# PSUM placement of the gated-norm sums of squares and the expert products in the SSM tail

A Trainium2 kernel in raw Bass, reviewed for correctness before it was run.

## The reference

~~~python
import numpy as np
import jax
import jax.numpy as jnp
def _softmax(x, axis=-1):
    return jax.nn.softmax(x, axis=axis)
def _gelu(x):
    return jax.nn.gelu(x, approximate=True)
def _silu(x):
    return jax.nn.silu(x)
def _sigmoid(x):
    return jax.nn.sigmoid(x)
def _layernorm(x, axis=-1, eps=1e-05):
    m = jnp.mean(x, axis=axis, keepdims=True)
    v = jnp.var(x, axis=axis, keepdims=True)
    return (x - m) / jnp.sqrt(v + eps)
def _scatter_add(tgt, idx, src, axis=0):
    return tgt.at[idx].add(src)
def _segment_sum(src, seg, n):
    return jax.ops.segment_sum(src, seg, n)
kernel_name = 'mk_seq_preln_d2_jaxref_r8_cd940a'
def setup_inputs(seed: int=0):
    np.random.seed(seed)
    _w = jnp.asarray
    def _L0_attn_setup():
        import jax, jax.numpy as jnp
        import numpy as np
        B, S, HID = (2, 512, 512)
        H, HKV, D = (32, 8, 128)
        G = H // HKV
        EPS = 1e-06
        def _reference_tuple_inner(hidden_states, Wq, bq, Wk, bk, Wv, bv, Wo, M, z):
            b, s, _ = hidden_states.shape
            q = (hidden_states @ Wq.T + bq).reshape(b, s, H, D)
            k = (hidden_states @ Wk.T + bk).reshape(b, s, HKV, D)
            v = (hidden_states @ Wv.T + bv).reshape(b, s, HKV, D)
            sig_q = jax.nn.elu(q) + 1.0
            sig_k = jax.nn.elu(k) + 1.0
            q_sel = sig_q[:, :, ::G, :]
            num = jnp.einsum('bshd,hde->bshe', q_sel, M)
            den = jnp.einsum('bshd,hd->bsh', q_sel, z)[..., None] + EPS
            retrieved = num / den
            out_heads = jnp.repeat(retrieved, G, axis=2)
            output = out_heads.reshape(b, s, H * D) @ Wo.T
            M_new = M + jnp.einsum('bshd,bshe->hde', sig_k, v)
            z_new = z + sig_k.sum(axis=(0, 1))
            return (output, M_new, z_new)
        key = jax.random.key(seed)
        ks = jax.random.split(key, 10)
        s = 0.02
        return {'hidden_states': jax.random.normal(ks[0], (B, S, HID), jnp.float32), 'Wq': jax.random.normal(ks[1], (H * D, HID), jnp.float32) * s, 'bq': jnp.zeros((H * D,), jnp.float32), 'Wk': jax.random.normal(ks[2], (HKV * D, HID), jnp.float32) * s, 'bk': jnp.zeros((HKV * D,), jnp.float32), 'Wv': jax.random.normal(ks[3], (HKV * D, HID), jnp.float32) * s, 'bv': jnp.zeros((HKV * D,), jnp.float32), 'Wo': jax.random.normal(ks[4], (HID, H * D), jnp.float32) * s, 'M': jax.random.normal(ks[5], (HKV, D, D), jnp.float32), 'z': jax.random.uniform(ks[6], (HKV, D), jnp.float32) * 100.0 + 1.0}
    _L0_attn_in = _L0_attn_setup()
    def _L0_ffn_setup():
        import jax, jax.numpy as jnp
        import numpy as np
        R = 16
        NUM_EXPERTS = 8
        TOP_K = 2
        LORA_ALPHA = 32
        SCALING = LORA_ALPHA / R
        key = jax.random.key(seed)
        ks = jax.random.split(key, 6)
        d_in, d_out = (512, 512)
        x = jax.random.normal(ks[0], (4, 256, d_in), dtype=jnp.float32)
        W_base = jax.random.normal(ks[1], (d_out, d_in), dtype=jnp.float32) * 0.02
        b_base = jax.random.normal(ks[2], (d_out,), dtype=jnp.float32) * 0.02
        W_router = jax.random.normal(ks[3], (NUM_EXPERTS, d_in), dtype=jnp.float32) * 0.01
        A = jax.random.normal(ks[4], (NUM_EXPERTS, R, d_in), dtype=jnp.float32) * 0.02
        B = jax.random.normal(ks[5], (NUM_EXPERTS, d_out, R), dtype=jnp.float32) * 0.02
        return {'x': x, 'W_base': W_base, 'b_base': b_base, 'W_router': W_router, 'A': A, 'B': B}
    _L0_ffn_in = _L0_ffn_setup()
    def _L1_attn_setup():
        import jax, jax.numpy as jnp
        import numpy as np
        H = 128
        P = 64
        G = 8
        N = 128
        CS = 128
        K = 4
        DIM = 512
        INTER = H * P
        CONV_DIM = INTER + 2 * G * N
        EPS = 1e-05
        def segment_sum(x):
            T = x.shape[-1]
            x = jnp.repeat(x[..., None], T, axis=-1)
            x = jnp.where(jnp.tril(jnp.ones((T, T), dtype=bool), -1), x, 0.0)
            s = jnp.cumsum(x, axis=-2)
            return jnp.where(jnp.tril(jnp.ones((T, T), dtype=bool), 0), s, -jnp.inf)
        key = jax.random.key(seed)
        ks = jax.random.split(key, 8)
        Bz, L = (1, 256)
        return {'hidden_states': jax.random.normal(ks[0], (Bz, L, DIM), jnp.float32), 'in_proj_w': jax.random.normal(ks[1], (INTER + CONV_DIM + H, DIM), jnp.float32) * 0.02, 'conv_w': jax.random.normal(ks[2], (CONV_DIM, 1, K), jnp.float32) * 0.2, 'conv_b': jnp.zeros((CONV_DIM,), jnp.float32), 'dt_bias': jnp.log(jnp.exp(jnp.linspace(0.001, 0.1, H)) - 1.0).astype(jnp.float32), 'A_log': jnp.log(jax.random.uniform(ks[3], (H,), jnp.float32, 1.0, 16.0)), 'D': jnp.ones((H,), jnp.float32), 'norm_w': jnp.ones((INTER,), jnp.float32), 'out_proj_w': jax.random.normal(ks[4], (DIM, INTER), jnp.float32) * 0.02}
    _L1_attn_in = _L1_attn_setup()
    def _L1_ffn_setup():
        import jax, jax.numpy as jnp
        import numpy as np
        NUM_EXPERTS = 4
        HIDDEN = 512
        RANK = 8
        ALPHA = 8.0
        SCALE = ALPHA / RANK
        key = jax.random.key(seed)
        ks = jax.random.split(key, 6)
        B, T, H, E, R = (4, 512, HIDDEN, NUM_EXPERTS, RANK)
        x = jax.random.normal(ks[0], (B, T, H), dtype=jnp.float32)
        W_up = jax.random.normal(ks[1], (H, H), dtype=jnp.float32) / np.sqrt(H)
        gate_w = jax.random.normal(ks[2], (E, H), dtype=jnp.float32) / np.sqrt(H)
        expert_bias = jnp.zeros((E,), dtype=jnp.float32)
        lora_A = jax.random.normal(ks[3], (E, R, H), dtype=jnp.float32) / np.sqrt(H)
        lora_B = jax.random.normal(ks[4], (E, H, R), dtype=jnp.float32) * 0.01
        return {'x': x, 'W_up': W_up, 'gate_w': gate_w, 'expert_bias': expert_bias, 'lora_A': lora_A, 'lora_B': lora_B}
    _L1_ffn_in = _L1_ffn_setup()
    _d = {'L0_attn_hidden_states': _L0_attn_in['hidden_states'], 'L0_attn_Wq': _L0_attn_in['Wq'], 'L0_attn_bq': _L0_attn_in['bq'], 'L0_attn_Wk': _L0_attn_in['Wk'], 'L0_attn_bk': _L0_attn_in['bk'], 'L0_attn_Wv': _L0_attn_in['Wv'], 'L0_attn_bv': _L0_attn_in['bv'], 'L0_attn_Wo': _L0_attn_in['Wo'], 'L0_attn_M': _L0_attn_in['M'], 'L0_attn_z': _L0_attn_in['z'], 'L0_ffn_W_base': _L0_ffn_in['W_base'], 'L0_ffn_b_base': _L0_ffn_in['b_base'], 'L0_ffn_W_router': _L0_ffn_in['W_router'], 'L0_ffn_A': _L0_ffn_in['A'], 'L0_ffn_B': _L0_ffn_in['B'], 'L1_attn_in_proj_w': _L1_attn_in['in_proj_w'], 'L1_attn_conv_w': _L1_attn_in['conv_w'], 'L1_attn_conv_b': _L1_attn_in['conv_b'], 'L1_attn_dt_bias': _L1_attn_in['dt_bias'], 'L1_attn_A_log': _L1_attn_in['A_log'], 'L1_attn_D': _L1_attn_in['D'], 'L1_attn_norm_w': _L1_attn_in['norm_w'], 'L1_attn_out_proj_w': _L1_attn_in['out_proj_w'], 'L1_ffn_W_up': _L1_ffn_in['W_up'], 'L1_ffn_gate_w': _L1_ffn_in['gate_w'], 'L1_ffn_expert_bias': _L1_ffn_in['expert_bias'], 'L1_ffn_lora_A': _L1_ffn_in['lora_A'], 'L1_ffn_lora_B': _L1_ffn_in['lora_B']}
    _x0 = _d['L0_attn_hidden_states']
    _d['L0_attn_hidden_states'] = jax.random.normal(jax.random.fold_in(jax.random.key(seed), 1), (4, 256, 512), dtype=_x0.dtype)
    del _x0
    return _d
def reference(L0_attn_hidden_states, L0_attn_Wq, L0_attn_bq, L0_attn_Wk, L0_attn_bk, L0_attn_Wv, L0_attn_bv, L0_attn_Wo, L0_attn_M, L0_attn_z, L0_ffn_W_base, L0_ffn_b_base, L0_ffn_W_router, L0_ffn_A, L0_ffn_B, L1_attn_in_proj_w, L1_attn_conv_w, L1_attn_conv_b, L1_attn_dt_bias, L1_attn_A_log, L1_attn_D, L1_attn_norm_w, L1_attn_out_proj_w, L1_ffn_W_up, L1_ffn_gate_w, L1_ffn_expert_bias, L1_ffn_lora_A, L1_ffn_lora_B):
    def _L0_attn_ref(hidden_states, Wq, bq, Wk, bk, Wv, bv, Wo, M, z):
        import jax, jax.numpy as jnp
        import numpy as np
        B, S, HID = (2, 512, 512)
        H, HKV, D = (32, 8, 128)
        G = H // HKV
        EPS = 1e-06
        def _reference_tuple_inner(hidden_states, Wq, bq, Wk, bk, Wv, bv, Wo, M, z):
            b, s, _ = hidden_states.shape
            q = (hidden_states @ Wq.T + bq).reshape(b, s, H, D)
            k = (hidden_states @ Wk.T + bk).reshape(b, s, HKV, D)
            v = (hidden_states @ Wv.T + bv).reshape(b, s, HKV, D)
            sig_q = jax.nn.elu(q) + 1.0
            sig_k = jax.nn.elu(k) + 1.0
            q_sel = sig_q[:, :, ::G, :]
            num = jnp.einsum('bshd,hde->bshe', q_sel, M)
            den = jnp.einsum('bshd,hd->bsh', q_sel, z)[..., None] + EPS
            retrieved = num / den
            out_heads = jnp.repeat(retrieved, G, axis=2)
            output = out_heads.reshape(b, s, H * D) @ Wo.T
            M_new = M + jnp.einsum('bshd,bshe->hde', sig_k, v)
            z_new = z + sig_k.sum(axis=(0, 1))
            return (output, M_new, z_new)
        return _reference_tuple_inner(hidden_states, Wq, bq, Wk, bk, Wv, bv, Wo, M, z)[0]
    def _L0_ffn_ref(x, W_base, b_base, W_router, A, B):
        import jax, jax.numpy as jnp
        import numpy as np
        R = 16
        NUM_EXPERTS = 8
        TOP_K = 2
        LORA_ALPHA = 32
        SCALING = LORA_ALPHA / R
        orig_shape = x.shape
        d_in = x.shape[-1]
        x_flat = x.reshape(-1, d_in)
        logits = x_flat @ W_router.T
        probs = jax.nn.softmax(logits, axis=-1)
        topk_probs, topk_idx = jax.lax.top_k(probs, TOP_K)
        topk_probs = topk_probs / jnp.sum(topk_probs, axis=-1, keepdims=True)
        onehot = jax.nn.one_hot(topk_idx, NUM_EXPERTS, dtype=x.dtype)
        combine = jnp.einsum('nk,nke->ne', topk_probs, onehot)
        h = jnp.einsum('nd,erd->ner', x_flat, A)
        hw = h * combine[:, :, None]
        expert_out = jnp.einsum('ner,eor->no', hw, B) * SCALING
        base_out = x_flat @ W_base.T + b_base
        out = base_out + expert_out
        return out.reshape(*orig_shape[:-1], W_base.shape[0])
    def _L1_attn_ref(hidden_states, in_proj_w, conv_w, conv_b, dt_bias, A_log, D, norm_w, out_proj_w):
        import jax, jax.numpy as jnp
        import numpy as np
        H = 128
        P = 64
        G = 8
        N = 128
        CS = 128
        K = 4
        DIM = 512
        INTER = H * P
        CONV_DIM = INTER + 2 * G * N
        EPS = 1e-05
        def segment_sum(x):
            T = x.shape[-1]
            x = jnp.repeat(x[..., None], T, axis=-1)
            x = jnp.where(jnp.tril(jnp.ones((T, T), dtype=bool), -1), x, 0.0)
            s = jnp.cumsum(x, axis=-2)
            return jnp.where(jnp.tril(jnp.ones((T, T), dtype=bool), 0), s, -jnp.inf)
        Bz, L, _ = hidden_states.shape
        proj = hidden_states @ in_proj_w.T
        gate = proj[..., :INTER]
        hBC = proj[..., INTER:INTER + CONV_DIM]
        dt = proj[..., INTER + CONV_DIM:]
        xc = jnp.transpose(hBC, (0, 2, 1))
        xc = jax.lax.conv_general_dilated(xc, conv_w, (1,), [(K - 1, 0)], dimension_numbers=('NCH', 'OIH', 'NCH'), feature_group_count=CONV_DIM) + conv_b[None, :, None]
        hBC = jax.nn.silu(jnp.transpose(xc, (0, 2, 1)))
        x = hBC[..., :INTER].reshape(Bz, L, H, P)
        Bm = hBC[..., INTER:INTER + G * N].reshape(Bz, L, G, N)
        Cm = hBC[..., INTER + G * N:].reshape(Bz, L, G, N)
        Bm = jnp.repeat(Bm, H // G, axis=2)
        Cm = jnp.repeat(Cm, H // G, axis=2)
        dt = jax.nn.softplus(dt + dt_bias)
        A = -jnp.exp(A_log)
        D_residual = D[None, None, :, None] * x
        A_dt = A[None, None, :] * dt
        x_dt = x * dt[..., None]
        Cn = L // CS
        Ac = jnp.transpose(A_dt.reshape(Bz, Cn, CS, H), (0, 3, 1, 2))
        xch = x_dt.reshape(Bz, Cn, CS, H, P)
        Bch = Bm.reshape(Bz, Cn, CS, H, N)
        Cch = Cm.reshape(Bz, Cn, CS, H, N)
        A_cumsum = jnp.cumsum(Ac, axis=-1)
        Lmat = jnp.exp(segment_sum(Ac))
        Gm = jnp.einsum('bclhn,bcshn->bclsh', Cch, Bch)
        M = Gm * jnp.transpose(Lmat, (0, 2, 3, 4, 1))
        Y_diag = jnp.einsum('bclsh,bcshp->bclhp', M, xch)
        decay_states = jnp.exp(A_cumsum[..., -1:] - A_cumsum)
        B_decay = Bch * jnp.transpose(decay_states, (0, 2, 3, 1))[..., None]
        states = jnp.einsum('bclhn,bclhp->bchpn', B_decay, xch)
        states_cat = jnp.concatenate([jnp.zeros_like(states[:, :1]), states], axis=1)
        A_last = jnp.pad(A_cumsum[..., -1], ((0, 0), (0, 0), (1, 0)))
        decay_chunk = jnp.exp(segment_sum(A_last))
        new_states = jnp.einsum('bhij,bjhpn->bihpn', decay_chunk, states_cat)
        states = new_states[:, :-1]
        state_decay = jnp.transpose(jnp.exp(A_cumsum), (0, 2, 3, 1))
        Y_off = jnp.einsum('bclhn,bchpn->bclhp', Cch, states) * state_decay[..., None]
        y = (Y_diag + Y_off).reshape(Bz, L, H, P) + D_residual
        y = y.reshape(Bz, L, INTER)
        var = jnp.mean(jnp.square(y), axis=-1, keepdims=True)
        y = y * jax.lax.rsqrt(var + EPS) * norm_w
        y = y * jax.nn.silu(gate)
        return y @ out_proj_w.T
    def _L1_ffn_ref(x, W_up, gate_w, expert_bias, lora_A, lora_B):
        import jax, jax.numpy as jnp
        import numpy as np
        NUM_EXPERTS = 4
        HIDDEN = 512
        RANK = 8
        ALPHA = 8.0
        SCALE = ALPHA / RANK
        B, T, H = x.shape
        E = gate_w.shape[0]
        x_flat = x.reshape(-1, H)
        logits = x_flat @ gate_w.T + expert_bias
        top1 = jnp.argmax(logits, axis=-1)
        one_hot = jax.nn.one_hot(top1, E, dtype=x_flat.dtype)
        base_out = jnp.einsum('bth,oh->bto', x, W_up)
        z = jnp.einsum('nh,erh->ner', x_flat, lora_A)
        d = jnp.einsum('ner,ehr->neh', z, lora_B) * SCALE
        delta = jnp.einsum('neh,ne->nh', d, one_hot)
        return base_out + delta.reshape(B, T, H)
    x = L0_attn_hidden_states
    x = x + _L0_attn_ref(_layernorm(x, axis=-1), L0_attn_Wq, L0_attn_bq, L0_attn_Wk, L0_attn_bk, L0_attn_Wv, L0_attn_bv, L0_attn_Wo, L0_attn_M, L0_attn_z)
    x = x + _L0_ffn_ref(_layernorm(x, axis=-1), L0_ffn_W_base, L0_ffn_b_base, L0_ffn_W_router, L0_ffn_A, L0_ffn_B)
    x = x + _L1_attn_ref(_layernorm(x, axis=-1), L1_attn_in_proj_w, L1_attn_conv_w, L1_attn_conv_b, L1_attn_dt_bias, L1_attn_A_log, L1_attn_D, L1_attn_norm_w, L1_attn_out_proj_w)
    x = x + _L1_ffn_ref(_layernorm(x, axis=-1), L1_ffn_W_up, L1_ffn_gate_w, L1_ffn_expert_bias, L1_ffn_lora_A, L1_ffn_lora_B)
    return x
_drawn_inputs = setup_inputs
def setup_inputs(seed=0):
    import zlib
    import numpy as np
    out = dict(_drawn_inputs(seed))
    spreads = {'L0_attn_bq': (0.0, 0.8),
     'L0_attn_bk': (0.0, 0.1),
     'L0_attn_bv': (0.0, 0.1),
     'L1_attn_conv_b': (0.0, 0.1),
     'L1_attn_D': (1.0, 0.2),
     'L1_attn_norm_w': (1.0, 0.2),
     'L1_ffn_expert_bias': (0.0, 0.8)}
    factors = {'L0_attn_Wq': 8.0,
     'L0_attn_Wo': 8.0,
     'L0_attn_M': 8.0,
     'L0_attn_z': 8.0,
     'L0_ffn_b_base': 3.627,
     'L1_attn_dt_bias': 8.0,
     'L1_attn_A_log': 8.0,
     'L1_ffn_gate_w': 4.503,
     'L1_ffn_lora_A': 3.982,
     'L1_ffn_lora_B': 3.945}
    for name, (base, spread) in spreads.items():
        noise = np.random.default_rng([zlib.crc32(name.encode()), seed]).standard_normal(out[name].shape)
        drawn = base * np.exp(spread * noise) if base else spread * noise
        out[name] = jnp.asarray(drawn.astype(out[name].dtype))
    for name, factor in factors.items():
        out[name] = (out[name] * factor).astype(out[name].dtype)
    return out
~~~

## The kernel before

This version failed with a data race:

~~~text
PsumBankConflict: PSUM bank conflict (core 0): PE WRITE(bank) and the earlier DVE READ(bank) both use PSUM bank 2, partitions 0-31, and nothing orders them: the earlier instruction is DVE instruction #1796 and engine PE is only synchronized with DVE instructions through #1795. Two engines may not access one 2048-byte PSUM bank within the same 32-partition quadrant at the same time, reads included and whether or not their bytes overlap (here partitions 0-127 on DVE and 0-127 on PE): the bank is one single-ported RAM per partition and the hardware does not arbitrate. On trn2 the NEFF runs to completion and NRT reports TRAINIUM_NC_ERROR_TYPE_PSUM_COLLISION (NRT_EXEC_COMPLETED_WITH_ERR, code 1004), a colliding read can return corrupted data and a colliding Activation or DVE write is mostly dropped; measured for every pairing of a PE write, an Activation read or write and a DVE read or write in one block, clean across quadrants and across banks. Order the two with a semaphore wait, or put them on different banks. (neuron-cc's scheduler fences such pairs, in a pass concourse does not run; Tile serializes the accesses to each PSUM bank.)
[cut]
~~~

Parts that the change does not touch are left out, as marked.

~~~python
import concourse.bass as bass
import numpy as np
from concourse import mybir
from contextlib import ExitStack
F32 = mybir.dt.float32
F32R = mybir.dt.float32r
ALU = mybir.AluOpType
ACT = mybir.ActivationFunctionType
AX = mybir.AxisListType
P = 128
TOKENS, DIM = 1024, 512
NT = TOKENS // P
KT = DIM // P
HALF = 512
SEQS, CHUNKS = 4, 2
LN_EPS = 1e-5
AH, AG = 8, 4
DEN_EPS = 1e-6
SH, SP_, SG = 128, 64, 8
GH = SH // SG
UH = GH // 2
CT = UH * SP_ // P
INTER = SH * SP_
CONV_TILES = 2 + 2 * CT
PROJ_TILES = 2 + 4 * CT
TAPS = 4
PAR = CONV_TILES * (TAPS + 1) + 2 * 2 * CT
SSM_EPS = 1e-5
AW = 256
UNITS = SG * 2
UNIT = 2 * NT * UH + SEQS * UH
STEPS = 2 * NT
ORDER = [14, 10, 11, 15, 12, 13, 16, 17, 6, 0, 1, 7, 2, 3, 4, 5, 8, 9]
LEAD = 8
W_BUFS, WO_BUFS, ROW_BUFS = 3, CT, 4
def f(ap):
    return ap.bitcast(F32)
def taken(nc, sems, name):
    sems.append(nc.alloc_semaphore(name))
    return sems[-1]
def mixer_kernel(nc, x_in, wq, bq, wo, mt, z, ffn0, ffn1, w_in, w_dt, par, dt_bias, a_log, w_out, out):
    sems = []
    with ExitStack() as ctx:
        def sb(name, shape, dt=F32):
            return ctx.enter_context(nc.sbuf_tensor(name, shape, dt))
        x_saved = nc.dram_tensor("x_saved", (P, NT, DIM), F32, kind="Internal").ap()
        ncs_dram = nc.dram_tensor("ncs_rows", (NT, SH, P), F32, kind="Internal").ap()
        ecs_dram = nc.dram_tensor("ecs_rows", (SH, SEQS * P), F32, kind="Internal").ap()
        units_dram = nc.dram_tensor("units", (UNITS, P, UNIT), F32, kind="Internal").ap()
        bank = ctx.enter_context(nc.psum_tensor("bank", [P, 8, HALF], F32))
# ... lines 51 to 67 left out
class Norm:
    def __init__(self, nc, ctx, sems, tag, x, ident, bank, xn=None):
        self.x, self.ident, self.bank = x, ident, bank
        def sb(name, shape, dt=F32):
            return ctx.enter_context(nc.sbuf_tensor(f"{tag}_{name}", shape, dt))
# ... lines 73 to 137 left out
def norm_tensor(nc, pe, n, after=None):
    for t in range(NT):
# ... lines 140 to 142 left out
        for k in range(KT):
            last = nc.tensor.transpose(n.bank[:, t % 2, k * P:(k + 1) * P], n.xn[:, t % 2, k * P:(k + 1) * P],
                                       n.ident[:])
        last.then_inc(n.turned, 1)
        if after:
            after(t)
def three_pass(nc, out, ah, al, bh, bl, first, last):
    nc.tensor.matmul(out, ah, bh, start=first, stop=False)
    nc.tensor.matmul(out, ah, bl, start=False, stop=False)
    return nc.tensor.matmul(out, al, bh, start=False, stop=last)
def attention_block(nc, sems, x, xh, xl, ident, bank, x_in, wq, bq, wo, mt, z, next_weights, next_norm):
    with ExitStack() as ctx:
        def sb(name, shape, dt=F32):
            return ctx.enter_context(nc.sbuf_tensor("a_" + name, shape, dt))
# ... lines 157 to 200 left out
        with nc.Block() as block:
# ... lines 202 to 284 left out
            def _(dve):
# ... lines 286 to 326 left out
                next_norm.statistics(nc, NT - 1)
            @block.tensor
            def _(pe):
                pe.wait_ge(ident_ready, 1)
# ... lines 331 to 333 left out
                for i in range(AH + 2):
# ... lines 335 to 356 left out
                    if 1 <= i <= AH:
                        h = i - 1
                        pe.wait_ge(wo_summed, h + 1)
                        if h >= 1:
                            pe.wait_ge(mo_ready, h)
                        nc.tensor.matmul(bank[:, 4, :], mt_sb[:, h, :], wo_sum[:, h % 2, :],
                                         start=True, stop=True).then_inc(mo_done, 1)
                        pe.wait_ge(s_ready, h + 1)
                        for t in range(NT):
                            col = (h % 2) * NT + t
                            last = nc.tensor.matmul(bank[:, 5, col:col + 1], s[:, h % 2, t * P:(t + 1) * P],
                                                    z_sb[:, h:h + 1], start=True, stop=True)
                        last.then_inc(den_done, 1)
class ExpertWeights:
    def __init__(self, nc, ctx, sems, tag, w_base, w_a, w_router, w_b, bias, experts, rank):
        self.nc, self.sources = nc, (w_base, w_a, w_router, w_b, bias)
        self.experts, self.ER = experts, experts * rank
        def sb(name, shape, dt=F32):
            return ctx.enter_context(nc.sbuf_tensor(f"{tag}_{name}", shape, dt))
        self.base = [sb("wb_raw", [P, KT, DIM]), sb("wb_h", [P, KT, DIM], F32R), sb("wb_l", [P, KT, DIM], F32R)]
        self.a = [sb("wa_raw", [P, KT, AW]), sb("wa_h", [P, KT, AW], F32R), sb("wa_l", [P, KT, AW], F32R)]
        self.b = [sb("b_raw", [self.ER, DIM]), sb("b_h", [self.ER, DIM], F32R), sb("b_l", [self.ER, DIM], F32R)]
        self.bias = sb("bias", [P, bias.shape[-1]])
# ... lines 380 to 402 left out
def experts_block(nc, sems, tag, x, xh, xl, ident, bank, w, n, *, experts, rank, top2, scaling, split_low=False,
                  next_norm=None, out=None, finished=()):
    ER = experts * rank
    wa_h, wa_l, wb_h, wb_l, b_h, b_l, bias_sb = *w.a[1:], *w.base[1:], *w.b[1:], w.bias
    with ExitStack() as ctx:
        def sb(name, shape, dt=F32):
            return ctx.enter_context(nc.sbuf_tensor(f"{tag}_{name}", shape, dt))
# ... lines 410 to 433 left out
        with nc.Block() as block:
# ... lines 435 to 469 left out
            def _(dve):
# ... lines 471 to 525 left out
                for t in range(NT):
                    dve.wait_ge(out_done, t + 1)
                    nc.vector.tensor_tensor(x[:, t, :], x[:, t, :], bank[:, 4 + t % 4, :], ALU.add).then_inc(added, 1)
                    if next_norm:
                        dve.wait_ge(added, t + 1)
                        next_norm.statistics(nc, t)
            @block.tensor
            def _(pe):
                def base(t):
# ... lines 535 to 541 left out
                def products(t):
# ... lines 543 to 547 left out
                    for k in range(KT):
                        last = three_pass(nc, bank[:, 2 + t % 2, 0:AW], xh[:, k, tok], xl[:, k, tok],
                                          wa_h[:, k, :], wa_l[:, k, :], k == 0, k == KT - 1)
                    last.then_inc(a_done, 1)
# ... lines 552 to 557 left out
                for hf in range(2):
                    pe.wait_ge(hw_ready, (hf + 1) * NT // 2)
                    for q in range(NT // 2):
                        last = nc.tensor.transpose(bank[0:ER, hf, q * P:(q + 1) * P], hw[:, hf * NT // 2 + q, :],
                                                   ident[:])
                    last.then_inc(hw_turned, 1)
# ... lines 564 to 576 left out
def ssm_block(nc, ctx, sems, n, x_saved, ident, bank, acc, xh, xl, xdt, w_bufs, w_in, w_dt, par, dt_bias, a_log, w_out,
              ncs_dram, ecs_dram, units_dram, ffn, out):
    def sb(name, shape, dt=F32):
        return ctx.enter_context(nc.sbuf_tensor("m_" + name, shape, dt))
    def sem(name):
        return taken(nc, sems, ("m_" + name))
    CW = UH * P
    XW = UH * SP_
    CONV_PAR = CONV_TILES * (TAPS + 1)
# ... lines 586 to 598 left out
    ysq = sb("ysq", [P, CT, P])
    sq_acc = sb("sq_acc", [P, NT, P])
    ones = sb("ones", [P, 1])
    zg = sb("zg", [P, CT, P])
    z_l = sb("z_l", [P, 2, CT, P], F32R)
# ... lines 604 to 617 left out
    with ExitStack() as earlier:
        xc = earlier.enter_context(nc.sbuf_tensor("m_xc", [P, 2, CT, TOKENS], F32))
        gate = earlier.enter_context(nc.sbuf_tensor("m_gate", [P, 2, CT, TOKENS], F32))
# ... lines 621 to 628 left out
    E_N, E_RANK = 4, 8
    ER = E_N * E_RANK
    xs = xc[:, 0, :, :].rearrange("p c t -> p (c t)").rearrange("p (t d) -> p t d", t=NT)
    def weight_parts(flat):
        wa = flat[:, 0:KT * AW].rearrange("p (k c) -> p k c", k=KT)
        wb = flat[:, KT * AW:KT * (AW + DIM)].rearrange("p (k c) -> p k c", k=KT)
        return wa, wb, flat[0:ER, KT * (AW + DIM):KT * (AW + DIM) + DIM]
    wa_raw, wb_raw, b_raw = weight_parts(gate[:, 0, :, :].rearrange("p c t -> p (c t)"))
    wa_h, wb_h, b_h = weight_parts(xh[:].rearrange("p k t -> p (k t)"))
# ... lines 638 to 651 left out
    bias_sb = small_part(E_N)
    csmall = small_part(6 * NT).rearrange("p (i t) -> p i t", i=6)
    dt_loaded = sem("dt_loaded")
    bias_loaded = sem("bias_loaded")
# ... lines 656 to 727 left out
    ssum_done = sem("ssum_done")
    cvar_ready = sem("cvar_ready")
    csd_ready = sem("csd_ready")
    crs_ready = sem("crs_ready")
# ... lines 732 to 740 left out
    a_read = sem("a_read")
    hw_ready = sem("hw_ready")
    hw_turned = sem("hw_turned")
    hwt_hi = sem("hwt_hi")
    hwt_ready = sem("hwt_ready")
    lora_done = sem("lora_done")
    added = sem("added")
    stored = sem("stored")
    TILES = PROJ_TILES
    is_conv = [j < 2 + CT or 2 + 2 * CT <= j < 2 + 3 * CT for j in ORDER]
    conv_index = {n: sum(is_conv[:n]) for n in range(TILES) if is_conv[n]}
    gate_index = {n: n - sum(is_conv[:n]) for n in range(TILES) if not is_conv[n]}
    CONVS, GATES = len(conv_index), len(gate_index)
    LEAD_CONVS, LEAD_GATES = sum(is_conv[:LEAD]), LEAD - sum(is_conv[:LEAD])
    C_TILE = ORDER.index(1)
    PROJECTED = [[n] for n in range(10)] + [[10, 11], [12], [13, 14], [15], [16], [17]]
    EARLY = [[-1]] + [[n] for n in range(10)] + [[11], [12], [14], [15], [16]]
    LATE = [[]] * 10 + [[10], [], [13], [], [], []]
    X_LAST = {0: 15, 1: 5}
    def at(g, s):
        return g * STEPS + (s + 1 + STEPS)
    def pair(g, s):
        return g * (STEPS // 2) + (s // 2 + 1 + STEPS // 2)
    def tile_at(g, m):
        return g * TILES + (m + 1 + TILES)
    def conv_at(g, m):
        return g * CONVS + ((m // TILES) * CONVS + conv_index[m % TILES] + 1 + CONVS)
    def gate_at(g, m):
        return g * GATES + ((m // TILES) * GATES + gate_index[m % TILES] + 1 + GATES)
    def wo_at(g, half, k):
        return g * (2 * CT) + (half * CT + k + 1)
    def own(kind):
        return kind != "lead"
    def ahead(kind, s):
        return kind != "last" if s >= STEPS else kind != "lead"
    def behind(kind, s):
        return kind != "lead" and (s >= 0 or kind != "first")
    def has_tile(kind, m):
        return kind != "last" if m >= LEAD else kind != "lead"
    def place(m):
        j = ORDER[m % TILES]
        if j < 2:
            return gate[:, 0, 2 + j, :]
        half, j = (0, j - 2) if j < 2 + 2 * CT else (1, j - 2 - 2 * CT)
        return xc[:, half, j, :] if j < CT else gate[:, half, j - CT, :]
    def conv_par(m):
        j = ORDER[m % TILES]
        return (j if j < 2 + CT else j - CT) * (TAPS + 1)
    def both(m):
        return bank[:, 2 * (m % 2):2 * (m % 2) + 2, :]
    def spread(values):
        return values.unsqueeze(2).to_broadcast([P, UH, SP_])
    LAST = SG - 1
    HT = NT // 2
    SSUM_AT = AW
    def turn_bank(t):
        return t % 2 if t < HT else (t + 1) % 2
    def run(step, prepare):
        for s in range(NT, STEPS):
            prepare(s)
            step(-1, s, "lead")
        for g in range(SG):
            kind = "first" if g == 0 else "last" if g == SG - 1 else "middle"
            for s in range(STEPS):
                step(g, s, kind)
    with nc.Block() as block:
        @block.sync
        def _(sp):
            for counted in (clamped, decay_ready, mt_ready, x_turned, xdt_ready, diag_done, y_ready, sq_ready,
                            sq_summed, z_ready, zh_ready, zl_ready, out_done, acc_added):
                sp.sem_inc(counted, STEPS)
            for counted in (xdd_ready, off_done, off_ready):
                sp.sem_inc(counted, STEPS // 2)
            for counted in (first_tap, conv_done, silu_done):
                sp.sem_inc(counted, LEAD_CONVS)
            sp.sem_inc(gate_done, LEAD_GATES)
            sp.sem_inc(proj_done, LEAD)
            sp.sem_inc(w_hi, LEAD)
            sp.sem_inc(w_split, LEAD)
            sp.sem_inc(w_loaded[0], 16)
            sp.sem_inc(w_loaded[1], 16)
            def load_tile(g, m):
                n = m % TILES
                src = w_in[g + (m // TILES + (1 if n >= LEAD else 0)), ORDER[n]]
                sp.dma_start(w_raw[:, m % W_BUFS, :, :], src).then_inc(w_loaded[m % W_BUFS], 16)
            def load_rows(g, s):
                g, s = g + s // STEPS, s % STEPS
                src = ncs_units[g, s // NT, s % NT].rearrange("h s -> (h s)")
                sp.dma_start(mt[:, s % ROW_BUFS, :, :].rearrange("p h s -> p (h s)"),
                             src.unsqueeze(0).to_broadcast([P, CW])).then_inc(rows_loaded[s % ROW_BUFS], 16)
            def load_e(g, s):
                g, s = g + s // STEPS, s % STEPS
                b, slot = s % NT // CHUNKS, s // 2 % 2
                for part in range(2):
                    sp.dma_start(e[part * SP_:(part + 1) * SP_, slot, :, :],
                                 ecs_units[g, s // NT, part, :, b].unsqueeze(0).to_broadcast([SP_, CT, P])
                                 ).then_inc(e_loaded[slot], 16)
            def load_unit(g, half):
                sp.dma_start(unit[:, half, :], unit_parts[g, half]).then_inc(unit_loaded[half], 16)
            def load_wo(g, half, k):
                sp.dma_start(wo_raw[:, k % WO_BUFS, :], w_out[g, half * CT + k]).then_inc(wo_loaded[k % WO_BUFS], 16)
            def load_experts():
                sp.wait_ge(z_ready, at(LAST, NT - 1))
                sp.wait_ge(w_split, tile_at(LAST, LEAD - 1))
                sp.dma_start(wa_raw[:, :, 0:ER], w_a).then_inc(ew_loaded, 16)
                sp.dma_start(wa_raw[:, :, ER:ER + E_N], w_router).then_inc(ew_loaded, 16)
                sp.dma_start(wb_raw, w_base).then_inc(ew_loaded, 16)
                sp.dma_start(b_raw, w_b).then_inc(ew_loaded, 16)
                sp.dma_start(bias_sb, e_bias.to_broadcast([P, E_N])).then_inc(ew_loaded, 16)
            def load_residual():
                sp.wait_ge(x_stored, 16)
                sp.wait_ge(z_ready, at(LAST, NT - 1))
                for hf in range(2):
                    tiles = slice(hf * HT, (hf + 1) * HT)
                    sp.dma_start(xs[:, tiles, :], x_saved[:, tiles, :]).then_inc(xs_loaded[hf], 16)
            sp.dma_start(dt_raw, w_dt.rearrange("p k h -> p (k h)")).then_inc(dt_loaded, 16)
            for m in range(LEAD, LEAD + W_BUFS):
# ... lines 858 to 915 left out
        def _(pool):
            nc.gpsimd.memset(ones[:], 1.0)
            nc.gpsimd.memset(causal[:], 1.0).then_inc(pool_built, 1)
            pool.wait_ge(pool_built, 1)
            nc.gpsimd.affine_select(out=causal[:], in_=causal[:], compare_op=ALU.is_ge, fill=0.0, base=0,
                                    pattern=[[1, P]], channel_multiplier=-1).then_inc(pool_built, 1)
            nc.gpsimd.memset(ones_row, 1.0).then_inc(ones_ready, 1)
            nc.gpsimd.memset(sq_acc[:], 0.0).then_inc(sq_zeroed, 1)
            pool.wait_ge(sq_zeroed, 1)
            pool.wait_ge(dt_hi, 1)
# ... lines 926 to 948 left out
            def step(g, s, kind):
# ... lines 950 to 953 left out
                if own(kind):
# ... lines 955 to 960 left out
                    pool.wait_ge(sq_pair, g * STEPS + (s + 1))
                    nc.gpsimd.tensor_tensor(sq_acc[:, t, :], sq_acc[:, t, :], ysq[:, 0, :],
                                            ALU.add).then_inc(sq_first, 1)
                    pool.wait_ge(sq_first, g * STEPS + (s + 1))
                    nc.gpsimd.tensor_tensor(sq_acc[:, t, :], sq_acc[:, t, :], ysq[:, 1, :],
                                            ALU.add).then_inc(sq_summed, 1)
                if s % 2 == 1 and ahead(kind, s + 1):
                    to_chunk_end(g, s + 1)
                if kind == "last" and s == NT:
                    pool.wait_ge(z_ready, at(LAST, NT - 1))
                    nc.gpsimd.memset(wa_raw[:, :, ER + E_N:AW], 0.0).then_inc(ew_padded, 1)
                    pool.wait_ge(w_split, tile_at(LAST, LEAD - 1))
                    for expert in range(E_N):
# ... lines 974 to 998 left out
        def _(act):
# ... lines 1000 to 1067 left out
            def step(g, s, kind):
# ... lines 1069 to 1113 left out
                if kind == "last" and s == STEPS - 2:
                    act.wait_ge(crs_ready, 1)
                    for t in range(HT):
                        nc.scalar.activation(acc[:, t, :], acc[:, t, :], ACT.Identity,
                                             scale=csmall[:, 5, t:t + 1]).then_inc(scaled, 1)
            def root_of_sums(hf):
                act.wait_ge(cvar_ready, hf + 1)
                tiles = slice(hf * HT, (hf + 1) * HT)
                nc.scalar.activation(csmall[:, 1, tiles], csmall[:, 0, tiles], ACT.Sqrt).then_inc(csd_ready, 1)
            def root_of_variance(hf):
                act.wait_ge(nvar_ready, hf + 1)
                tiles = slice(hf * HT, (hf + 1) * HT)
                nc.scalar.activation(n.small[:, 1, tiles], n.small[:, 0, tiles], ACT.Sqrt).then_inc(nsd_ready, 1)
            def high(t):
                act.wait_ge(xn_turned, t + 1)
# ... lines 1129 to 1160 left out
        def _(dve):
# ... lines 1162 to 1278 left out
                    dve.wait_ge(cb_last_done, g + 2)
                    cb_evict(1)
                if ahead(kind, s + 1) and s != STEPS - 1:
                    times_dt(g, s + 1)
                if own(kind) and t == 1:
                    for k in range(CT):
                        wo_low(g, half, k)
                for m in EARLY[s]:
                    if has_tile(kind, m) and is_conv[m % TILES]:
                        taps(g, m)
                if s == STEPS - 2 and kind != "last":
                    dve.wait_ge(cb_first_done, g + 2)
                    cb_evict(0)
                if own(kind):
                    if s % 2 == 1:
                        dve.wait_ge(off_done, pair(g, s))
                        dve.wait_ge(e_loaded[s // 2 % 2], (g * 4 + (s // 4 + 1)) * 32)
                        off = e[:, s // 2 % 2, :, :]
                        nc.vector.tensor_tensor(off, bank[:, 5, :].rearrange("p (c l) -> p c l", c=CT), off,
                                                ALU.mult).then_inc(off_ready, 1)
                    dve.wait_ge(diag_done, at(g, s))
                    dve.wait_ge(ecs_stored, 16)
                    dve.wait_ge(sq_ready, at(g, s - 1))
                    dve.wait_ge(z_ready, at(g, s - 1))
                    for ct in range(CT):
                        d = half * CT + ct
                        last = nc.vector.scalar_tensor_tensor(
                            out=y[:, ct, :], in0=xc[:, half, ct, t * P:(t + 1) * P], scalar=par_dn[:, d:d + 1],
                            in1=bank[:, 4, ct * P:(ct + 1) * P], op0=ALU.mult, op1=ALU.add)
                    if s % 2 == 1:
                        last.then_inc(dx_added, 1)
                        dve.wait_ge(dx_added, g * (STEPS // 2) + (s // 2 + 1))
                        dve.wait_ge(off_ready, pair(g, s))
                        last = nc.vector.tensor_tensor(y[:], y[:], off, ALU.add)
                    last.then_inc(y_ready, 1)
                    dve.wait_ge(y_ready, at(g, s))
                    dve.wait_ge(zl_ready, at(g, s - 1))
                    if t == 0:
                        dve.wait_ge(gate_done, gate_at(g, half * LEAD - 1))
                    nc.vector.tensor_tensor(zg[:], y[:], gate[:, half, :, t * P:(t + 1) * P],
                                            ALU.mult).then_inc(z_ready, 1)
                if ahead(kind, s + 2):
                    mask(g, s + 2)
                if kind == "last" and s == STEPS - 3:
                    sums_to_scale(0)
                if s == STEPS - 1 and kind != "last":
                    times_dt(g, s + 1)
                for m in LATE[s]:
                    if has_tile(kind, m):
                        taps(g, m)
            def variance_of_sums(hf):
                tiles = slice(hf * HT, (hf + 1) * HT)
                dve.wait_ge(ssum_done, hf + 1)
                dve.wait_ge(w_split, tile_at(LAST, LEAD - 1))
                nc.vector.tensor_scalar(csmall[:, 0, tiles], bank[:, 2, SSUM_AT:][:, tiles], 1.0 / INTER, SSM_EPS,
                                        ALU.mult, ALU.add).then_inc(cvar_ready, 1)
            def sums_to_scale(hf):
                tiles = slice(hf * HT, (hf + 1) * HT)
                rsqrt_vector(nc, dve, link, csmall[:, :, tiles], csd_ready, hf + 1)
                dve.sem_inc(crs_ready, 1)
            def statistics(t):
                dve.wait_ge(combined, t + 1)
                return n.statistics(nc, t)
            def variance(hf, last):
                link(last)
                for t in range(hf * HT, (hf + 1) * HT):
                    last = nc.vector.bn_aggr(n.mv[:, t, :], n.stats[:, t, :])
                link(last)
                tiles = slice(hf * HT, (hf + 1) * HT)
                nc.vector.tensor_scalar(n.small[:, 0, tiles], n.mv[:, tiles, 1], LN_EPS, None,
                                        ALU.add).then_inc(nvar_ready, 1)
            def variance_to_scale(hf):
                tiles = slice(hf * HT, (hf + 1) * HT)
                rsqrt_vector(nc, dve, link, n.small[:, :, tiles], nsd_ready, hf + 1)
                link(nc.vector.scalar_tensor_tensor(out=n.small[:, 4, tiles], in0=n.mv[:, tiles, 0], scalar=-1.0,
                                                    in1=n.small[:, 5, tiles], op0=ALU.mult, op1=ALU.mult))
            def normalise(t):
                if t >= HT:
                    dve.wait_ge(xn_turned, t - HT + 1)
                nc.vector.tensor_scalar(xn[:, t % HT, :], acc[:, t, :], n.small[:, 5, t:t + 1], n.small[:, 4, t:t + 1],
                                        ALU.mult, ALU.add).then_inc(xn_ready, 1)
            def low(t):
                dve.wait_ge(xn_hi, t + 1)
                dve.wait_ge(ew_lo, min(t + 1, 7))
                nc.vector.tensor_tensor(xel[:, t, :, :], bank[:, turn_bank(t), :].rearrange("p (k c) -> p k c", k=KT),
                                        f(xeh[:, t, :, :]), ALU.subtract).then_inc(xn_lo, 1)
            def combine(t):
                dve.wait_ge(xs_loaded[1], 16)
                dve.wait_ge(acc_added, at(LAST, NT + t))
                nc.vector.scalar_tensor_tensor(out=acc[:, t, :], in0=acc[:, t, :], scalar=csmall[:, 5, t:t + 1],
                                               in1=xs[:, t, :], op0=ALU.mult, op1=ALU.add).then_inc(combined, 1)
            def choose(hf):
                tiles = slice(hf * HT, (hf + 1) * HT)
                ranks = rank_of.unsqueeze(1).to_broadcast([P, HT, E_N])
                p, marked, onehot = (sel[:, i, tiles, :] for i in range(3))
                dve.wait_ge(a_read, (hf + 1) * HT)
                dve.wait_ge(rank_ready, 1)
                dve.wait_ge(ew_loaded, 80)
                link(nc.vector.tensor_tensor(p, hl[:, tiles, ER:ER + E_N],
                                             bias_sb.unsqueeze(1).to_broadcast([P, HT, E_N]), ALU.add))
                link(nc.vector.tensor_reduce(best[:, 0, tiles], p, AX.X, ALU.max))
                link(nc.vector.tensor_tensor(marked, p, best[:, 0, tiles].unsqueeze(2).to_broadcast([P, HT, E_N]),
                                             ALU.is_equal))
                link(nc.vector.tensor_tensor(marked, marked, ranks, ALU.mult))
                link(nc.vector.tensor_reduce(best[:, 1, tiles], marked, AX.X, ALU.max))
                link(nc.vector.tensor_tensor(onehot, ranks, best[:, 1, tiles].unsqueeze(2).to_broadcast([P, HT, E_N]),
                                             ALU.is_equal))
                for t in range(hf * HT, (hf + 1) * HT):
                    nc.vector.tensor_tensor(hw[:, t, :].rearrange("p (e r) -> p e r", e=E_N),
# ... lines 1388 to 1430 left out
            for t in range(HT, NT):
                add_experts(t)
        @block.tensor
        def _(pe):
            def project(g, m, hf):
# ... lines 1436 to 1445 left out
            def turn(g, s):
# ... lines 1447 to 1451 left out
                for ct in range(CT):
                    last = nc.tensor.transpose(bank[:, 6, ct * P:(ct + 1) * P], xc[:, half, ct, t * P:(t + 1) * P],
                                               ident[:])
                last.then_inc(x_turned, 1)
            def diag(g, s):
# ... lines 1457 to 1459 left out
                for h in range(UH):
                    row = (h % 2) * SP_
                    last = nc.tensor.matmul(bank[row:row + SP_, 4, (h // 2) * P:(h // 2 + 1) * P],
                                            xdt[:, s % 2, h * SP_:(h + 1) * SP_], mt[:, s % ROW_BUFS, h, :],
                                            start=True, stop=True)
                last.then_inc(diag_done, 1)
            def across(g, s):
# ... lines 1467 to 1469 left out
                for ct in range(CT):
                    last = nc.tensor.matmul(bank[:, 5, ct * P:(ct + 1) * P], xdd[:, ct * P:(ct + 1) * P],
                                            cb_across[:, s % NT // CHUNKS, :], start=True, stop=True)
                last.then_inc(off_done, 1)
# ... lines 1474 to 1495 left out
            def prepare(s):
# ... lines 1497 to 1499 left out
                if s == 13:
                    pe.wait_ge(dt_ready, 1)
                    pe.wait_ge(positive_ready, 1)
                    for t in range(NT):
                        last = nc.tensor.transpose(bank[:, 4 + t // 4, (t % 4) * P:(t % 4 + 1) * P],
                                                   dt_cm[:, t * P:(t + 1) * P], ident[:])
                    last.then_inc(dt_turned, 1)
                    pe.wait_ge(exps_ready, 1)
                    for t in range(NT):
                        nc.tensor.transpose(bank[:, 6 + t // 4, (t % 4) * P:(t % 4 + 1) * P], ncs[:, t * P:(t + 1) * P],
                                            ident[:])
                    pe.wait_ge(packed_ready, 1)
                    for b in range(SEQS):
                        last = nc.tensor.transpose(bank[:, 4, b * P:(b + 1) * P], end[:, b, :], ident[:])
                    last.then_inc(rest_turned, 1)
                if s == 14:
                    pe.wait_ge(packed_ready, 3)
            def within(part):
                for i in range(CT):
                    cols = slice((part * CT + i) * P, (part * CT + i + 1) * P)
                    last = nc.tensor.matmul(bank[:, 5, i * P:(i + 1) * P], b_cm[:, cols], c_cm[:, cols],
                                            start=True, stop=True)
                return last
            def step(g, s, kind):
                if ahead(kind, s + 1) and s != STEPS - 1:
                    turn(g, s + 1)
                if own(kind):
                    diag(g, s)
                if s == STEPS - 2 and kind != "last":
                    pe.wait_ge(silu_done, conv_at(g, C_TILE))
                    pe.wait_ge(off_ready, pair(g, s - 1))
                    within(0).then_inc(cb_first_done, 1)
                if own(kind) and s % 2 == 1 and s != STEPS - 1:
                    across(g, s)
                todo = [m for m in PROJECTED[s] if has_tile(kind, m)]
                if s == STEPS - 1:
                    for m in todo:
                        project(g, m, 0)
                    if kind != "last":
                        pe.wait_ge(cb_ready, g * 2 + 4)
                    if own(kind):
                        across(g, s)
                    for m in todo:
                        project(g, m, 1)
                    if kind != "last":
                        pe.wait_ge(cb_across_ready, g + 2)
                        turn(g, s + 1)
                else:
                    for m in todo[:1]:
                        project(g, m, 0)
                        project(g, m, 1)
                if behind(kind, s - 1):
                    add_up(g, s - 1)
                if kind == "last" and s == STEPS - 4:
                    sums(0)
                if s != STEPS - 1:
                    for m in todo[1:]:
                        project(g, m, 0)
                        project(g, m, 1)
                if s == STEPS - 2 and kind != "last":
                    pe.wait_ge(cb_ready, g * 2 + 3)
                    within(1).then_inc(cb_last_done, 1)
                    pe.wait_ge(xdt_ready, at(g, s + 1))
                    for b in range(SEQS):
                        first = b * CHUNKS * P
                        last = nc.tensor.matmul(bank[:, 6, b * P:(b + 1) * P], b_cm[:, first:first + P],
                                                c_cm[:, first + P:first + 2 * P], start=True, stop=True)
                    last.then_inc(cb_across_done, 1)
            def sums(hf):
                pe.wait_ge(sq_summed, at(LAST, NT + (hf + 1) * HT - 1))
                pe.wait_ge(gate_done, gate_at(LAST, LEAD - 1))
                for t in range(hf * HT, (hf + 1) * HT):
                    last = nc.tensor.matmul(bank[:, 2, SSUM_AT + t:SSUM_AT + t + 1], sq_acc[:, t, :], ones[:],
                                            start=True, stop=True)
                last.then_inc(ssum_done, 1)
            def turn_norm(t):
                pe.wait_ge(xn_ready, t + 1)
                if t == HT + 1:
                    pe.wait_ge(hwt_ready, 1)
                elif t >= 2:
                    pe.wait_ge(xn_lo, t if t == HT else t - 1)
                for k in range(KT):
                    last = nc.tensor.transpose(bank[:, turn_bank(t), k * P:(k + 1) * P],
                                               xn[:, t % HT, k * P:(k + 1) * P], ident[:])
                last.then_inc(xn_turned, 1)
            def products(t):
                pe.wait_ge(xn_lo, t + 1)
                pe.wait_ge(ew_lo, 2)
                if t >= 2:
                    pe.wait_ge(a_read, t - 1)
                for k in range(KT):
                    last = three_pass(nc, bank[:, 2 + t % 2, 0:AW], xeh[:, t, k, :], xel[:, t, k, :],
                                      wa_h[:, k, :], wa_l[:, k, :], k == 0, k == KT - 1)
                last.then_inc(a_done, 1)
            def base(t):
                pe.wait_ge(ew_lo, 6)
                if t == 3:
                    pe.wait_ge(acc_added, at(LAST, STEPS - 1))
                if t >= HT:
                    pe.wait_ge(added, t - HT + 1)
                for k in range(KT):
                    three_pass(nc, bank[:, 4 + t % 4, :], xeh[:, t, k, :], xel[:, t, k, :],
                               wb_h[:, k, :], wb_l[:, k, :], k == 0, False)
            def turn_lora(hf):
                pe.wait_ge(hw_ready, (hf + 1) * HT)
                pe.wait_ge(xn_lo, HT - 1 if hf == 0 else NT - 1)
                for q in range(HT):
                    last = nc.tensor.transpose(bank[0:ER, hf, q * P:(q + 1) * P], hw[:, hf * HT + q, :], ident[:])
                last.then_inc(hw_turned, 1)
            def lora(t):
                hf, cols = t // HT, slice(t % HT * P, (t % HT + 1) * P)
                pe.wait_ge(hwt_ready, hf + 1)
                pe.wait_ge(ew_lo, 7)
                three_pass(nc, bank[:, 4 + t % 4, :], hwt_h[:, hf, cols], hwt_l[:, hf, cols],
                           b_h, b_l, False, True).then_inc(lora_done, 1)
            run(step, prepare)
            add_up(LAST, STEPS - 1)
            sums(1)
            turn_norm(0)
            turn_norm(1)
            products(0)
            turn_norm(2)
            products(1)
            turn_norm(3)
            products(2)
            products(3)
            for t in range(HT):
                base(t)
            turn_lora(0)
            turn_norm(4)
            for t in range(HT):
                lora(t)
            turn_norm(5)
            products(4)
            turn_norm(6)
            products(5)
            turn_norm(7)
            products(6)
            products(7)
            for t in range(HT, NT):
                base(t)
            turn_lora(1)
            for t in range(HT, NT):
# ... lines 1643 to 1649 left out
def _layout(i):
    wq = i["L0_attn_Wq"].reshape(AH * AG, P, KT, P).transpose(0, 3, 2, 1)
    wo = i["L0_attn_Wo"].reshape(DIM, AH, AG, P).transpose(1, 3, 2, 0)
    w = i["L1_attn_in_proj_w"]
    tiles = w[:INTER * 2 + 2 * SG * P].reshape(-1, P, KT, P).transpose(0, 3, 2, 1)
    nx = INTER // P
    gates, xs = tiles[:nx].reshape(SG, 2 * CT, P, KT, P), tiles[nx:2 * nx].reshape(SG, 2 * CT, P, KT, P)
    bs, cs = tiles[2 * nx:2 * nx + SG, None], tiles[2 * nx + SG:, None]
    w_in = np.concatenate([bs, cs, xs[:, :CT], gates[:, :CT], xs[:, CT:], gates[:, CT:]], 1)
    cp = np.concatenate([i["L1_attn_conv_w"][:, 0, :], i["L1_attn_conv_b"][:, None]], 1).reshape(-1, P, TAPS + 1)
# ... lines 1660 to 1663 left out
    arrays = {
        "x_in": i["L0_attn_hidden_states"].reshape(NT, P, DIM),
        "wq_in": wq, "bq_in": i["L0_attn_bq"].reshape(-1, P).T, "wo_in": wo,
        "mt_in": i["L0_attn_M"].transpose(2, 0, 1), "z_in": i["L0_attn_z"].T,
        "w_in": w_in, "w_dt_in": _by_contraction(w[INTER * 2 + 2 * SG * P:]),
        "par_in": np.concatenate([cp, d, nw], 2),
        "dt_bias_in": i["L1_attn_dt_bias"].reshape(SH, 1), "a_log_in": i["L1_attn_A_log"].reshape(SH, 1),
# ... lines 1671 to 1679 left out
def kernel(**inputs):
# ... lines 1681 to 1684 left out
    t = {k: nc.dram_tensor(k, v.shape, F32, kind="ExternalInput").ap() for k, v in arrays.items()}
    out = nc.dram_tensor("out", (NT, P, DIM), F32, kind="ExternalOutput").ap()
# ... lines 1687 to 1692 left out
~~~

## The change

The sums of squares for the SSM's gated norm move from spare columns of bank 2 to the first columns of bank 3. The first expert product tile, which uses bank 2, then no longer shares a bank with the vector engine's read of those sums. The second product tile does use bank 3, so it first waits until both halves of the sums have been read. That puts the wait one tile later in the tensor engine's stream, where it should cost little.

~~~diff
--- before.py
+++ after.py
@@ -791,9 +791,8 @@
     def spread(values):
         return values.unsqueeze(2).to_broadcast([P, UH, SP_])
     LAST = SG - 1
     HT = NT // 2
-    SSUM_AT = AW
     def turn_bank(t):
         return t % 2 if t < HT else (t + 1) % 2
     def run(step, prepare):
         for s in range(NT, STEPS):
@@ -1329,9 +1328,9 @@
             def variance_of_sums(hf):
                 tiles = slice(hf * HT, (hf + 1) * HT)
                 dve.wait_ge(ssum_done, hf + 1)
                 dve.wait_ge(w_split, tile_at(LAST, LEAD - 1))
-                nc.vector.tensor_scalar(csmall[:, 0, tiles], bank[:, 2, SSUM_AT:][:, tiles], 1.0 / INTER, SSM_EPS,
+                nc.vector.tensor_scalar(csmall[:, 0, tiles], bank[:, 3, tiles], 1.0 / INTER, SSM_EPS,
                                         ALU.mult, ALU.add).then_inc(cvar_ready, 1)
             def sums_to_scale(hf):
                 tiles = slice(hf * HT, (hf + 1) * HT)
                 rsqrt_vector(nc, dve, link, csmall[:, :, tiles], csd_ready, hf + 1)
@@ -1568,9 +1567,9 @@
             def sums(hf):
                 pe.wait_ge(sq_summed, at(LAST, NT + (hf + 1) * HT - 1))
                 pe.wait_ge(gate_done, gate_at(LAST, LEAD - 1))
                 for t in range(hf * HT, (hf + 1) * HT):
-                    last = nc.tensor.matmul(bank[:, 2, SSUM_AT + t:SSUM_AT + t + 1], sq_acc[:, t, :], ones[:],
+                    last = nc.tensor.matmul(bank[:, 3, t:t + 1], sq_acc[:, t, :], ones[:],
                                             start=True, stop=True)
                 last.then_inc(ssum_done, 1)
             def turn_norm(t):
                 pe.wait_ge(xn_ready, t + 1)
@@ -1584,8 +1583,10 @@
                 last.then_inc(xn_turned, 1)
             def products(t):
                 pe.wait_ge(xn_lo, t + 1)
                 pe.wait_ge(ew_lo, 2)
+                if t == 1:
+                    pe.wait_ge(cvar_ready, 2)
                 if t >= 2:
                     pe.wait_ge(a_read, t - 1)
                 for k in range(KT):
                     last = three_pass(nc, bank[:, 2 + t % 2, 0:AW], xeh[:, t, k, :], xel[:, t, k, :],
~~~

## The check

The check is the build for the chip, then a run in the instruction-level simulator with its race detector on. The run must end, and the outputs must be finite and agree with the reference within bounds. The ways it can end:

A. it passes
B. a data race: two accesses to the same memory (SBUF, PSUM or DRAM) that nothing orders, a PSUM bank conflict among them
C. a semaphore race: a wait that different increments can meet, or an increment or clear that is not ordered with a wait and can change what the wait sees
D. deadlock or hang: instructions wait on each other for ever, whether the build finds the cycle, the simulator stops, or the run times out
E. NaN or inf turns up in an output or on the way
F. wrong values: finite, but they differ from the reference by more than the check allows
G. a read of memory that was never written or still holds another tile's data, or an access out of bounds
H. the build refuses the kernel: no space, an operand or instruction that the hardware rules do not allow, or a check of the builder such as low-precision accumulation
I. the chip stops the program with an error

## The review, before the run

**The old conflict.** `sums(1)` wrote bank 2 and `variance_of_sums(1)` read it on DVE. `products(0)` then wrote bank 2 after only `xn_lo >= 1` and `ew_lo >= 2`. The report says PE knew DVE through #1795 and the read was #1796. This fits `variance_of_sums(1)` standing just behind `low(0)`. The disjoint columns did not help, because the rule in the Trainium skill's PSUM page is per bank and quadrant, reads included.

**New order on bank 3, PE against DVE.**
- `sums(0)` writes columns 0–3. DVE reads after `ssum_done >= 1`.
- `sums(1)` writes columns 4–7. It waits for `sq_summed` at step 15 of the last group, which should follow from DVE's `y_ready` of that step. `variance_of_sums(0)` must precede `sums_to_scale(0)` at step 13, so its read is older.
- DVE reads columns 4–7 after `ssum_done >= 2`.
- `products(1)` is the next writer and now waits `cvar_ready >= 2`. Only `variance_of_sums` increments it, once per half, on the reading instruction itself. The value 2 therefore means both reads are complete.
- `products(3)` follows in PE order and also waits `a_read >= 2`.

**Earlier users of bank 3.** Projection tiles use `both(m)`, so odd tiles own banks 2 and 3 together. In the last group only tiles 0–7 are projected. Tile 7 is `ORDER[7] = 17`, a gate tile, and `sums` waits `gate_done` for tile `LEAD - 1`. That covered bank 2 before and covers bank 3 now, provided the hidden eviction reads the pair before its increment. Tile 5's conv reads must already precede tile 7's projection.

**Bank 2.** After the move, `products(0)` follows only the tile 7 eviction, which PE has waited for. `products(2)` waits `a_read >= 1`.

**Deadlock.** PE runs `sums(1)`, `turn_norm(0)`, `turn_norm(1)`, `products(0)`, `turn_norm(2)`, `products(1)`. The new wait needs DVE to reach `variance_of_sums(1)` without anything PE issues later. A position after `low(3)` would hang, because `turn_norm(3)` comes after `products(1)`. The report argues against that. If the colliding write was `products(0)`, the read had already run before it. If it was `products(2)`, PE knew DVE through `low(2)`, which needs only `turn_norm(2)`. Both allow progress.

**Accumulation bits and data.** Each sum is a one-column matmul with `start=True, stop=True`, so clearing the bank's bits harms nothing. `sums(1)` leaves columns 0–3 alone, and they have been read. `products(1)` overwrites columns 0–255 only after both reads.

**Shapes and names.** `bank[:, 3, tiles]` is [128, 4], matching `csmall[:, 0, tiles]`. `bank[:, 3, t:t + 1]` is [128, 1]. Both visible uses of `SSUM_AT` are replaced.

**The rest of the tail.**
- `turn_norm` uses banks 0 and 1, from `turn_norm(2)` on behind `xn_lo` or `hwt_ready`.
- `turn_lora(0)` takes bank 0 after `low(2)`. `turn_lora(1)` takes bank 1 after `low(6)`.
- `base(0)` and `base(1)` follow the step 15 reads of banks 4 and 5 through `sq_summed`. `base(2)` follows the `xdt_ready` chain for bank 6.
- `base(3)` waits `acc_added` for bank 7. `base(4)` to `base(7)` wait `added`.

**Values.** The arithmetic is unchanged: same operands, scale and epsilon. The zero padding of `wa_raw` keeps the 256-column product initialised.

**Least trust.** The hidden DVE tail sequence deserves the least trust. It fixes where `variance_of_sums(1)` stands, and the earlier run may have stopped before the second half of the tail was checked. A second race there is the main remaining risk.

Chances: A 74%, B 11%, C 1%, D 5%, E 1%, F 5%, G 1%, H 1%, I 1%.

Forecast: A

## The result

The version passed the check. It also gave the right result on a Trainium2 chip.

## Why

**What the earlier run decides.** The version before failed with `PsumBankConflict` on bank 2: a PE write against an earlier DVE read, DVE instruction #1796, with PE knowing DVE only through #1795. In the old code the sums were read from bank 2 by `variance_of_sums`. Bank 2 was next written by `sums(1)` (for the first half's read), then by `products(0)`. With the sums in bank 3 and one added wait, the check passes. So the unordered sharing of bank 2 was the fault. The report, as far as it is printed, names neither the trip of the read nor the PE instruction.

**The read against the next product tile.** In the tail, bank 3 is now written by `sums(0)`, `sums(1)`, `products(1)`, `products(3)`, `products(5)` and `products(7)`, since `2 + t % 2` gives 3 for odd `t`. The added line in `products` is `pe.wait_ge(cvar_ready, 2)` at `t == 1`. In the shown code `cvar_ready` rises only on the reading `tensor_scalar` itself, once per half. The value 2 therefore says that both reads are complete. The later odd product tiles follow in PE order and need nothing more from this semaphore.

A wait for 1 would have promised only the first read, of columns 0–3. The read of columns 4–7 would then have rested on other waits. Disjoint columns do not help, because the conflict rule goes by bank and quadrant. The wait for 1 was not run.

**`sums(1)` against the first read.** `sums(1)` writes bank 3 again with no wait on `cvar_ready`. It waits `sq_summed` for step 15 of the last group, while `sums_to_scale(0)` at step 13 needs a root that itself needs the first read. The chain from DVE through `sq_summed` runs partly through lines left out. The pass shows that it holds. Had this pair been the reported one, moving both to bank 3 would have moved the conflict with them.

**Earlier users of bank 3.** Odd projection tiles use banks 2 and 3 through `both(m)`. In the last group `has_tile` admits only tiles 0–7, and tile 7 is the last odd one. `sums` waits `gate_done` for `gate_at(LAST, LEAD - 1)`, which is 7·8 + (3 + 1 + 8) = 68. The count reaches 4 from the initial increment, 4 from the lead group, 7·8 from groups 0–6 and 4 from the last, also 68. So every counted gate eviction is over before the first sum is written.

**Progress.** In PE order stand `sums(1)`, `turn_norm(0)`, `turn_norm(1)`, `products(0)`, `turn_norm(2)`, then the new wait in `products(1)`. The holder is `variance_of_sums(1)` on DVE. It waits `ssum_done` for 2, given by `sums(1)`, and `w_split`. The run ended, so DVE reaches it without needing `turn_norm(3)`, which PE issues only after `products(1)`. A place behind `low(3)` would have closed a cycle (not run).

**Values.** Each sum is one matmul with `start=True, stop=True`. Clearing the bank's written-bits drops no partial sum, because nothing accumulates there at that time. Operands, scale and epsilon stay the same; only the location (bank and columns) changes.

**Not settled.** No run leaves the new wait out. If DVE's second read stands before `low(1)`, the existing `xn_lo` wait in `products(1)` might already order it. Whether the old writer was `products(0)` or `products(2)` is also open.

## On a chip

The simulator's race detector checks for an order, while on the chip the PSUM bank is not arbitrated, and a collision ends in status 1004 with possibly wrong data; this rests on the Trainium skill's PSUM page. PSUM data and written-bits also start as the last kernel left them, which the `start=True` on the sums and on the first product pass answers in the shown code. Here the chip run gave the right result.

## The review in hindsight

The forecast was right. The step that decided it was: "The value 2 therefore means both reads are complete", drawn from the increment sitting on the reading instruction and from one increment per half. The review also followed bank 3 forward to `products(3)` and back to the projection tiles, instead of only clearing bank 2.

The deadlock step was sound: it used the old report to bound where `variance_of_sums(1)` can stand, and the run ended. One gap is real but small. The review took the old pair to be the second read against a product tile, with two candidates. `sums(1)` against the first read was a third writer of that bank, set aside by "should follow from DVE's `y_ready`", which the shown lines do not complete. Had that been the pair, the change would have carried it to bank 3. The pass closes it.

## What to carry to other kernels

When a PSUM result moves to another bank to end a conflict, list every writer and reader of the new bank, before and after, because the next user of that bank inherits the hazard. Put the wait on a semaphore that the reading instruction itself increments, and count it to the last read, not the first. Then check in both engines' code order that the reader needs nothing issued behind the new wait. Different columns of one bank are no protection, since the Trainium skill's PSUM page sets the rule by bank and quadrant.
